# Completion waits around the GpSimd instructions that work on part of the partitions (mask constants, V ones columns, first-block mask repair) in a raw-Bass pre-LN block: windowed attention, then an FFN with token-derived weight updates

A Trainium2 kernel in raw Bass, reviewed for correctness before it was run.

## The reference

~~~python
import numpy as np
import jax
import jax.numpy as jnp
def _softmax(x, axis=-1):
    return jax.nn.softmax(x, axis=axis)
def _gelu(x):
    return jax.nn.gelu(x, approximate=True)
def _silu(x):
    return jax.nn.silu(x)
def _sigmoid(x):
    return jax.nn.sigmoid(x)
def _layernorm(x, axis=-1, eps=1e-05):
    m = jnp.mean(x, axis=axis, keepdims=True)
    v = jnp.var(x, axis=axis, keepdims=True)
    return (x - m) / jnp.sqrt(v + eps)
def _scatter_add(tgt, idx, src, axis=0):
    return tgt.at[idx].add(src)
def _segment_sum(src, seg, n):
    return jax.ops.segment_sum(src, seg, n)
kernel_name = 'mk_seq_preln_d1_jaxref_r8_37098c'
def setup_inputs(seed: int=0):
    np.random.seed(seed)
    _w = jnp.asarray
    def _L0_attn_setup():
        import jax, jax.numpy as jnp
        import numpy as np
        D_MODEL = 128
        N_HEADS = 16
        WINDOW = 32
        SEQ = 512
        BATCH = 1
        NEG_INF = -1e+30
        key = jax.random.key(seed)
        ks = jax.random.split(key, 5)
        scale = 0.02
        inp = {'x': jax.random.normal(ks[0], (BATCH, SEQ, D_MODEL), jnp.float32)}
        for i, name in enumerate(['Wq', 'Wk', 'Wv', 'Wo']):
            inp[name] = jax.random.normal(ks[1 + i], (D_MODEL, D_MODEL), jnp.float32) * scale
        for name in ['bq', 'bk', 'bv', 'bo']:
            inp[name] = jnp.zeros((D_MODEL,), jnp.float32)
        return inp
    _L0_attn_in = _L0_attn_setup()
    def _L0_ffn_setup():
        import jax, jax.numpy as jnp
        import numpy as np
        LORA_DIM = 16
        LORA_TOKEN_INDEX = 1
        B, S, D, H = (4, 256, 128, 512)
        key = jax.random.key(seed)
        ks = jax.random.split(key, 6)
        x = jax.random.normal(ks[0], (B, S, D), dtype=jnp.float32)
        W1 = jax.random.normal(ks[1], (H, D), dtype=jnp.float32) * 0.02
        b1 = jnp.zeros((H,), dtype=jnp.float32)
        W2 = jax.random.normal(ks[2], (D, H), dtype=jnp.float32) * 0.02
        b2 = jnp.zeros((D,), dtype=jnp.float32)
        scale = jnp.asarray(0.001, dtype=jnp.float32)
        return {'x': x, 'W1': W1, 'b1': b1, 'W2': W2, 'b2': b2, 'scale': scale}
    _L0_ffn_in = _L0_ffn_setup()
    _d = {'L0_attn_x': _L0_attn_in['x'], 'L0_attn_Wq': _L0_attn_in['Wq'], 'L0_attn_bq': _L0_attn_in['bq'], 'L0_attn_Wk': _L0_attn_in['Wk'], 'L0_attn_bk': _L0_attn_in['bk'], 'L0_attn_Wv': _L0_attn_in['Wv'], 'L0_attn_bv': _L0_attn_in['bv'], 'L0_attn_Wo': _L0_attn_in['Wo'], 'L0_attn_bo': _L0_attn_in['bo'], 'L0_ffn_W1': _L0_ffn_in['W1'], 'L0_ffn_b1': _L0_ffn_in['b1'], 'L0_ffn_W2': _L0_ffn_in['W2'], 'L0_ffn_b2': _L0_ffn_in['b2'], 'L0_ffn_scale': _L0_ffn_in['scale']}
    _x0 = _d['L0_attn_x']
    _d['L0_attn_x'] = jax.random.normal(jax.random.fold_in(jax.random.key(seed), 1), (1, 2048, 128), dtype=_x0.dtype)
    del _x0
    return _d
def reference(L0_attn_x, L0_attn_Wq, L0_attn_bq, L0_attn_Wk, L0_attn_bk, L0_attn_Wv, L0_attn_bv, L0_attn_Wo, L0_attn_bo, L0_ffn_W1, L0_ffn_b1, L0_ffn_W2, L0_ffn_b2, L0_ffn_scale):
    def _L0_attn_ref(x, Wq, bq, Wk, bk, Wv, bv, Wo, bo):
        import jax, jax.numpy as jnp
        import numpy as np
        D_MODEL = 128
        N_HEADS = 16
        WINDOW = 32
        SEQ = 512
        BATCH = 1
        NEG_INF = -1e+30
        B, S, D = x.shape
        H = N_HEADS
        hd = D // H
        q = (x @ Wq + bq).reshape(B, S, H, hd).transpose(0, 2, 1, 3)
        k = (x @ Wk + bk).reshape(B, S, H, hd).transpose(0, 2, 1, 3)
        v = (x @ Wv + bv).reshape(B, S, H, hd).transpose(0, 2, 1, 3)
        scale = 1.0 / jnp.sqrt(jnp.asarray(hd, x.dtype))
        scores = jnp.einsum('bhqd,bhkd->bhqk', q, k) * scale
        i = jnp.arange(S)[:, None]
        j = jnp.arange(S)[None, :]
        allowed = (j <= i) & (i - j < WINDOW)
        scores = jnp.where(allowed, scores, NEG_INF)
        attn = jax.nn.softmax(scores, axis=-1)
        out = jnp.einsum('bhqk,bhkd->bhqd', attn, v)
        out = out.transpose(0, 2, 1, 3).reshape(B, S, D)
        return out @ Wo + bo
    def _L0_ffn_ref(x, W1, b1, W2, b2, scale):
        import jax, jax.numpy as jnp
        import numpy as np
        LORA_DIM = 16
        LORA_TOKEN_INDEX = 1
        B, S, D, H = (4, 256, 128, 512)
        Bx, Sx, Dx = x.shape
        Hx = W1.shape[0]
        lt = jax.lax.dynamic_slice_in_dim(x, LORA_TOKEN_INDEX, LORA_DIM, axis=1)
        even = lt[:, ::2, :]
        odd = lt[:, 1::2, :]
        m1 = (even[:, :4, :, None] * odd[:, :4, None, :]).reshape(Bx, Hx, Dx)
        m2 = (even[:, 4:, :, None] * odd[:, 4:, None, :]).reshape(Bx, Dx, Hx)
        h = jnp.einsum('bsd,hd->bsh', x, W1) + scale * jnp.einsum('bsd,bhd->bsh', x, m1) + b1
        h = jax.nn.gelu(h, approximate=False)
        out = jnp.einsum('bsh,oh->bso', h, W2) + scale * jnp.einsum('bsh,boh->bso', h, m2) + b2
        return out
    x = L0_attn_x
    x = x + _L0_attn_ref(_layernorm(x, axis=-1), L0_attn_Wq, L0_attn_bq, L0_attn_Wk, L0_attn_bk, L0_attn_Wv, L0_attn_bv, L0_attn_Wo, L0_attn_bo)
    x = x + _L0_ffn_ref(_layernorm(x, axis=-1), L0_ffn_W1, L0_ffn_b1, L0_ffn_W2, L0_ffn_b2, L0_ffn_scale)
    return x
_drawn_inputs = setup_inputs
def setup_inputs(seed=0):
    import zlib
    import numpy as np
    out = dict(_drawn_inputs(seed))
    spreads = {'L0_attn_bq': (0.0, 0.8),
     'L0_attn_bk': (0.0, 0.8),
     'L0_attn_bv': (0.0, 0.383),
     'L0_attn_bo': (0.0, 0.1),
     'L0_ffn_b1': (0.0, 0.323),
     'L0_ffn_b2': (0.0, 0.1)}
    factors = {'L0_attn_Wq': 8.0, 'L0_attn_Wk': 8.0, 'L0_attn_Wv': 6.297}
    for name, (base, spread) in spreads.items():
        noise = np.random.default_rng([zlib.crc32(name.encode()), seed]).standard_normal(out[name].shape)
        drawn = base * np.exp(spread * noise) if base else spread * noise
        out[name] = jnp.asarray(drawn.astype(out[name].dtype))
    for name, factor in factors.items():
        out[name] = (out[name] * factor).astype(out[name].dtype)
    return out
~~~

## The kernel before

This version failed with a data race:

~~~text
RaceCondition: Serialization hazard (Pool instruction with Q7 core 4 reading SBUF partitions 64-79 then Pool instruction with Q7 core 0 reading SBUF partitions 64-79): the earlier instruction is Pool instruction #10 and engine Pool is only synchronized with Pool instructions through #7 when the current instruction issues; two Q7 cores both reading, or both writing, the same 16 SBUF partitions at the same time can corrupt data and hang the Pool engine (seen on trn2 hardware). Make the Pool engine wait for the earlier instruction's completion before it issues the current one.
Earlier instruction:
I-223 :  PL TensorScalarAffineSelect out=[dt.bfloat16@ident_bf_set:[[128, 128], [1, 128]]] in=[R[Pool_zero], dt.float32@ones_set:[[128, 128], [1, 128]]] base=0 pattern=[[-1, 128]] channel_multiplier=1 compare_op=AluOpType.is_equal fill_value=nan  update:S[consts]++1
Current instruction:
I-224 :  PL TensorScalarAffineSelect out=[dt.bfloat16@band_set+4096:[[64, 32], [1, 32]]] in=[R[Pool_val_-246811958_225], dt.bfloat16@band_set+4096:[[64, 32], [1, 32]]] base=0 pattern=[[-1, 32]] channel_multiplier=1 compare_op=AluOpType.is_ge fill_value=nan  update:S[consts]++1
~~~

~~~python
from contextlib import ExitStack
import concourse.bass as bass
from concourse import mybir
from concourse.alu_op_type import AluOpType as ALU
ACT = mybir.ActivationFunctionType
F32 = mybir.dt.float32
BF16 = mybir.dt.bfloat16
U32 = mybir.dt.uint32
AX = mybir.AxisListType
P = 128
D = 128
HEADS, HD = 16, 8
GH = 4
NG = HEADS // GH
WIN = 32
CHUNK = 256
BLOCKS = CHUNK // WIN
TILES = CHUNK // P
UNITS = 4
UB = BLOCKS // UNITS
KW = CHUNK + WIN
VC = GH * HD + GH
NEG = -1e30
EPS = 1e-5
HID = 512
HC = HID // P
LORA_AT = 1
FT = 4
FC = FT * P
def block_kernel(nc, x, Wq, bq, Wk, bk, Wv, bv, Wo, bo, W1, b1, W2, b2, scale, out):
    S = x.shape[1]
    NT = S // P
    NCH = S // CHUNK
    SUPER = NCH // 2
    SU = 2 * UNITS
    NU = SUPER * SU
    NF = S // FC
    x_t = x.rearrange("a (t p) d -> p (a t) d", p=P)
    out_t = out.rearrange("a (t p) d -> p (a t) d", p=P)
    with ExitStack() as ctx:
        def sb(name, shape, dt=F32):
            return ctx.enter_context(nc.sbuf_tensor(name, shape, dt))
        def two(name, shape, dt=F32):
            return [sb(f"{name}{i}", shape, dt) for i in range(2)]
        def bank(name):
            return ctx.enter_context(nc.psum_tensor(name, [P, 512], F32))
        def sem(name):
            return ctx.enter_context(nc.semaphore(name))
        x_sb = sb("x_sb", [P, NT, D])
        x_bo = sb("x_bo", [P, NT, D])
        x1 = sb("x1", [P, NT, D])
        wq, wk, wv, wo = (sb(n, [P, D]) for n in ("wq", "wk", "wv", "wo"))
        w1 = sb("w1", [P, HC, D])
        w2 = sb("w2", [P, HID])
        w1T = sb("w1T", [P, HID])
        w2T = sb("w2T", [P, HC, D])
        bqc, bkc, bvc, scale_c = (sb(n, [P, 1]) for n in ("bqc", "bkc", "bvc", "scale_c"))
        b1c = sb("b1c", [P, HC])
        bo_row, b2_row = (sb(n, [P, D]) for n in ("bo_row", "b2_row"))
        ident = sb("ident", [P, P])
        ident_bf = sb("ident_bf", [P, P], BF16)
        shift = sb("shift", [P, P])
        pick = sb("pick", [P, 2 * HC])
        ones = sb("ones", [P, P])
        half = sb("half", [P, NT])
        band = sb("band", [P, 2, WIN], BF16)
        stats1 = sb("stats1", [P, NT, 6])
        mv1 = sb("mv1", [P, NT, 2])
        var1 = sb("var1", [P, NT])
        rstd1 = sb("rstd1", [P, NT])
        xn = two("xn", [P, TILES, D])
        xT = two("xT", [P, CHUNK])
        rest = sb("rest", [P, 2, CHUNK])
        q_parts = two("q_parts", [P, 3, CHUNK], BF16)
        k_parts = two("k_parts", [P, 3, KW], BF16)
        QA = two("QA", [P, NG, GH, CHUNK], BF16)
        QB = two("QB", [P, NG, GH, CHUNK], BF16)
        KA = two("KA", [P, NG, KW], BF16)
        KB = two("KB", [P, NG, KW], BF16)
        V = two("V", [P, BLOCKS + 1, NG, VC])
        rowmax = two("rowmax", [P, UB * NG])
        centred = two("centred", [P, UB * NG, 2 * WIN])
        probs = two("probs", [P, UB * NG * 2 * WIN])
        probsT = two("probsT", [P, UB, NG, 2, WIN])
        rden = sb("rden", [P, NG, GH])
        att = two("att", [P, D])
        attT = sb("attT", [P, P])
        stats2 = sb("stats2", [P, 6])
        mv2_tile = sb("mv2_tile", [P, 2])
        mv2 = sb("mv2", [P, NT, 2])
        var2 = sb("var2", [P, NT])
        rstd2 = sb("rstd2", [P, NT])
        xn2 = two("xn2", [P, FT, D])
        x2T = two("x2T", [P, FC])
        pair1 = sb("pair1", [P, HC, D])
        pair2 = sb("pair2", [P, HC, HC, D // HC])
        hidden = two("hidden", [P, HC, FC])
        y = two("y", [P, FT, D])
        bank_s = [bank("bank_s0"), bank("bank_s1")]
        bank_o = [bank("bank_o0"), bank("bank_o1")]
        bank_t, bank_qk, bank_v, bank_w = (bank(n) for n in ("bank_t", "bank_qk", "bank_v", "bank_w"))
        qa_scr, qb_scr, ka_scr, kb_scr = (
            [nc.dram_tensor(f"{n}_scr{i}", (P, parts, width), BF16).ap() for i in range(2)]
            for n, parts, width in (("qa", 4, CHUNK), ("qb", 2, CHUNK), ("ka", 4, KW), ("kb", 2, KW)))
        x_first, x_rest, w_in = sem("x_first"), sem("x_rest"), sem("w_in")
        consts, zeroed, q_zeroed, mask_set = sem("consts"), sem("zeroed"), sem("q_zeroed"), sem("mask_set")
        zeroed_v, mask_v = sem("zeroed_v"), sem("mask_v")
        wT_ps, wT_sb = sem("wT_ps"), sem("wT_sb")
        dve_ln, var1_done, rstd1_done, xn_done = (sem(n) for n in ("dve_ln", "var1_done", "rstd1_done", "xn_done"))
        xT_ps, xT_done, qk_ps, v_ps = (sem(n) for n in ("xT_ps", "xT_done", "qk_ps", "v_ps"))
        high_done, rest_done, mid_done, parts_done = (sem(n) for n in ("high_done", "rest_done", "mid_done", "parts_done"))
        scr_in = [sem("scr_in0"), sem("scr_in1")]
        stacked = [sem("stacked0"), sem("stacked1")]
        v_done, v_set, x_bo_done = sem("v_done"), sem("v_set"), sem("x_bo_done")
        s_ps, max_done, centred_done, probs_done, probsT_done, pv_ps = (
            sem(n) for n in ("s_ps", "max_done", "centred_done", "probs_done", "probsT_done", "pv_ps"))
        rden_done, att_done, attT_ps, attT_done, wo_ps, x1_done, st2_done, ag2_done, mv2_done = (
            sem(n) for n in ("rden_done", "att_done", "attT_ps", "attT_done", "wo_ps", "x1_done", "st2_done", "ag2_done", "mv2_done"))
        var2_done, rstd2_done, xn2_done, x2T_ps, x2T_done = (
            sem(n) for n in ("var2_done", "rstd2_done", "xn2_done", "x2T_ps", "x2T_done"))
        even_ps, pairs_done, update_ps, weff_done = (
            sem(n) for n in ("even_ps", "pairs_done", "update_ps", "weff_done"))
        h_ps, hidden_done, y_ps, x1b_done, y_done, stored = (
            sem(n) for n in ("h_ps", "hidden_done", "y_ps", "x1b_done", "y_done", "stored"))
        N_W = 16
        SCR = 6 * 16
        STACKS = 10 * 16
        def ge(eng, s, value):
            if not isinstance(value, int) or value > 0:
                eng.wait_ge(s, value)
        def by_query(bank_):
            return bank_[:, 0:CHUNK].rearrange("p (n q) -> p q n", q=WIN)
        def turns(eng, body):
            body(0)
            with eng.Fori(1, SUPER - 1) as turn:
                body(turn)
            body(SUPER - 1)
        def is_last(turn):
            return isinstance(turn, int) and turn == SUPER - 1
        block = ctx.enter_context(nc.Block())
        @block.sync
        def _(sp):
            sp.dma_start(x_sb[:, 0:TILES], x_t[:, 0:TILES]).then_inc(x_first, 16)
            for dst, src in ((wq[:], Wq), (wk[:], Wk), (wv[:], Wv)):
                sp.dma_start(dst, src).then_inc(w_in, 16)
            for dst, src in ((bqc, bq), (bkc, bk), (bvc, bv)):
                sp.dma_start(dst[:], src.rearrange("(p a) -> p a", a=1)).then_inc(w_in, 16)
            sp.dma_start(x_sb[:, TILES:], x_t[:, TILES:]).then_inc(x_rest, 16)
            sp.dma_start(bo_row[:], bo.partition_broadcast(P)).then_inc(w_in, 16)
            sp.dma_start(wo[:], Wo).then_inc(w_in, 16)
            sp.dma_start(w1[:], W1.rearrange("(c p) d -> p c d", p=P)).then_inc(w_in, 16)
            sp.dma_start(w2[:], W2).then_inc(w_in, 16)
            for c in range(HC):
                sp.dma_start(b1c[:, c:c + 1], b1[c * P:(c + 1) * P].rearrange("(p a) -> p a", a=1)).then_inc(w_in, 16)
            sp.dma_start(b2_row[:], b2.partition_broadcast(P)).then_inc(w_in, 16)
            sp.dma_start(scale_c[:], scale.partition_broadcast(P)).then_inc(w_in, 16)
            def restack(turn, b):
                c = 2 * turn + b
                sp.wait_ge(parts_done, c + 1)
                for rep in range(2):
                    sp.dma_start(qa_scr[b][:, rep::2], q_parts[b][:, 0:2]).then_inc(scr_in[b], 16)
                    sp.dma_start(ka_scr[b][:, 2 * rep:2 * rep + 2], k_parts[b][:, 1:3]).then_inc(scr_in[b], 16)
                sp.dma_start(qb_scr[b], q_parts[b][:, 0::2]).then_inc(scr_in[b], 16)
                sp.dma_start(kb_scr[b], k_parts[b][:, 0::2]).then_inc(scr_in[b], 16)
                if isinstance(turn, int) and turn == 0:
                    sp.wait_ge(q_zeroed, 1 + b)
                ge(sp, s_ps, UNITS * (c - 1))
                sp.wait_ge(scr_in[b], SCR * turn + SCR)
                sp.dma_start(KA[b][:], ka_scr[b].rearrange("(g r) c t -> (r c) g t", g=NG)).then_inc(stacked[b], 16)
                sp.dma_start(KB[b][0:64], kb_scr[b].rearrange("(g r) c t -> (r c) g t", g=NG)).then_inc(stacked[b], 16)
                for hh in range(GH):
                    for q, scr, n in ((QA, qa_scr, 4), (QB, qb_scr, 2)):
                        rows = scr[b].rearrange("(g h r) c t -> h (r c) g t", g=NG, h=GH)[hh]
                        sp.dma_start(q[b][n * HD * hh:n * HD * (hh + 1), :, hh, :], rows).then_inc(stacked[b], 16)
            def body(turn):
                restack(turn, 0)
                restack(turn, 1)
            turns(sp, body)
            for f in range(NF):
                sp.wait_ge(y_done, f + 1)
                sp.dma_start(out_t[:, f * FT:(f + 1) * FT], y[f % 2][:]).then_inc(stored, 16)
            sp.wait_ge(stored, 16 * NF)
        @block.gpsimd
        def _(pool):
            nc.gpsimd.memset(ones[:], 1.0).then_inc(zeroed, 1)
            nc.gpsimd.memset(half[:], -0.5).then_inc(zeroed, 1)
            nc.gpsimd.memset(band[:], 0.0).then_inc(zeroed, 1)
            pool.wait_ge(zeroed, 3)
            nc.gpsimd.affine_select(out=ident[:], in_=ones[:], compare_op=ALU.is_equal, fill=0.0, base=0,
                                    pattern=[[-1, P]], channel_multiplier=1).then_inc(consts, 1)
            nc.gpsimd.affine_select(out=ident_bf[:], in_=ones[:], compare_op=ALU.is_equal, fill=0.0, base=0,
                                    pattern=[[-1, P]], channel_multiplier=1).then_inc(consts, 1)
            for r in (64, 96):
                nc.gpsimd.affine_select(out=band[r:r + WIN, 0], in_=band[r:r + WIN, 0], compare_op=ALU.is_ge, fill=NEG,
                                        base=0, pattern=[[-1, WIN]], channel_multiplier=1).then_inc(consts, 1)
                nc.gpsimd.affine_select(out=band[r:r + WIN, 1], in_=band[r:r + WIN, 1], compare_op=ALU.is_gt, fill=NEG,
                                        base=0, pattern=[[1, WIN]], channel_multiplier=-1).then_inc(consts, 1)
            nc.gpsimd.affine_select(out=shift[:], in_=ones[:], compare_op=ALU.is_equal, fill=0.0, base=1,
                                    pattern=[[-1, P]], channel_multiplier=1).then_inc(consts, 1)
            nc.gpsimd.affine_select(out=pick[:], in_=ones[:, 0:2 * HC], compare_op=ALU.is_equal, fill=0.0,
                                    base=-(LORA_AT + 1), pattern=[[-2, 2 * HC]],
                                    channel_multiplier=1).then_inc(consts, 1)
            def ln1_rstd(n, t0, t1):
                pool.wait_ge(var1_done, n)
                nc.gpsimd.tensor_tensor(rstd1[:, t0:t1], var1[:, t0:t1], half[:, t0:t1], ALU.pow).then_inc(rstd1_done, 1)
            def parts(turn, b):
                c = 2 * turn + b
                pool.wait_ge(mid_done, 2 * c + 2)
                nc.gpsimd.tensor_tensor(q_parts[b][:, 2], rest[:, 0], q_parts[b][:, 1], ALU.subtract)
                nc.gpsimd.tensor_tensor(k_parts[b][:, 0, WIN:], rest[:, 1], k_parts[b][:, 1, WIN:], ALU.subtract)
                if isinstance(c, int) and c == 0:
                    nc.gpsimd.memset(k_parts[0][:, :, 0:WIN], 0.0).then_inc(parts_done, 1)
                else:
                    nc.gpsimd.tensor_copy(k_parts[b][:, :, 0:WIN], k_parts[1 - b][:, :, CHUNK:KW]).then_inc(parts_done, 1)
            pool.wait_ge(consts, 8)
            ln1_rstd(1, 0, TILES)
            for b in range(2):
                nc.gpsimd.memset(V[b][:], 0.0).then_inc(zeroed, 1)
                pool.wait_ge(zeroed, 4 + b)
                for hh in range(GH):
                    nc.gpsimd.memset(V[b][hh * WIN:(hh + 1) * WIN, :, :, GH * HD + hh:GH * HD + hh + 1],
                                     1.0).then_inc(v_set, 1)
            parts(0, 0)
            ln1_rstd(2, TILES, NT)
            pool.wait_ge(w_in, 16 * N_W)
            pool.wait_ge(x_rest, 16)
            nc.gpsimd.tensor_tensor(x_bo[:], x_sb[:], bo_row[:].unsqueeze(1).to_broadcast([P, NT, D]),
                                    ALU.add).then_inc(x_bo_done, 1)
            def body(turn):
                for b in range(2):
                    c = 2 * turn + b
                    last = is_last(turn)
                    if not (last and b == 1):
                        parts(turn if b == 0 else turn + 1, 1 - b)
                        if isinstance(turn, int) and turn == 0 and b == 1:
                            pool.wait_ge(s_ps, UNITS)
                            nc.gpsimd.tensor_copy(
                                KB[0][64:96, :, 0:WIN],
                                band[64:96, 1:2].to_broadcast([WIN, NG, WIN])).then_inc(mask_set, 1)
            turns(pool, body)
            pool.wait_ge(var2_done, 1)
            nc.gpsimd.tensor_tensor(rstd2[:], var2[:], half[:], ALU.pow).then_inc(rstd2_done, 1)
            nc.gpsimd.tensor_tensor(x_bo[:], x1[:], b2_row[:].unsqueeze(1).to_broadcast([P, NT, D]),
                                    ALU.add).then_inc(x1b_done, 1)
        @block.tensor
        def _(pe):
            pe.wait_ge(consts, 8)
            pe.wait_ge(w_in, 16 * N_W)
            for c in range(HC):
                nc.tensor.transpose(bank_s[0][:, c * P:(c + 1) * P], w1[:, c], ident[:])
            for c in range(HC):
                mm = nc.tensor.transpose(bank_s[1][:, c * P:(c + 1) * P], w2[:, c * P:(c + 1) * P], ident[:])
            mm.then_inc(wT_ps, 1)
            def turn_x(c, b):
                pe.wait_ge(xn_done, c + 1)
                ge(pe, xT_done, c)
                for t in range(TILES):
                    mm = nc.tensor.transpose(bank_t[:, t * P:(t + 1) * P], xn[b][:, t], ident[:])
                mm.then_inc(xT_ps, 1)
            def project(c, b):
                pe.wait_ge(xT_done, c + 1)
                ge(pe, rest_done, c)
                nc.tensor.matmul(bank_qk[:, 0:CHUNK], wq[:], xT[b][:], start=True, stop=True)
                nc.tensor.matmul(bank_qk[:, CHUNK:], wk[:], xT[b][:], start=True, stop=True).then_inc(qk_ps, 1)
                ge(pe, v_done, c)
                for t in range(TILES):
                    mm = nc.tensor.matmul(bank_v[:, t * D:(t + 1) * D], xT[b][:, t * P:(t + 1) * P], wv[:],
                                          start=True, stop=True)
                mm.then_inc(v_ps, 1)
            def scores(turn, s):
                k, b, u = SU * turn + s, s // UNITS, s % UNITS
                if u == 0:
                    pe.wait_ge(stacked[b], STACKS * turn + STACKS)
                    if b == 0 and not (isinstance(turn, int) and turn == 0):
                        pe.wait_ge(mask_set, 1)
                ge(pe, centred_done, k - 1)
                for i in range(UB):
                    j = UB * u + i
                    for g in range(NG):
                        dst = bank_s[s % 2][:, (i * NG + g) * 2 * WIN:(i * NG + g + 1) * 2 * WIN]
                        nc.tensor.matmul(dst, QA[b][:, g].rearrange("p h t -> p (h t)")[:, j::BLOCKS],
                                         KA[b][:, g, j * WIN:(j + 2) * WIN], start=True, stop=False)
                        mm = nc.tensor.matmul(dst, QB[b][:, g].rearrange("p h t -> p (h t)")[:, j::BLOCKS],
                                              KB[b][:, g, j * WIN:(j + 2) * WIN], start=False, stop=True)
                mm.then_inc(s_ps, 1)
            def values(turn, s):
                k, b, u = SU * turn + s, s // UNITS, s % UNITS
                if u == 0:
                    c = 2 * turn + b
                    pe.wait_ge(v_done, c + 1)
                if s % 2 == 0:
                    ge(pe, att_done, (SU // 2) * turn + s // 2 - 1)
                pe.wait_ge(probsT_done, k + 1)
                o = bank_o[(s // 2) % 2]
                for i in range(UB):
                    j = UB * u + i
                    q = j % (P // WIN)
                    for g in range(NG):
                        for w in range(2):
                            mm = nc.tensor.matmul(o[q * WIN:(q + 1) * WIN, g * VC:(g + 1) * VC],
                                                  probsT[s % 2][:, i, g, w, :], V[b][:, j + w, g, :],
                                                  start=(w == 0), stop=(w == 1))
                mm.then_inc(pv_ps, 1)
            def turn_att(tile, odd):
                pe.wait_ge(att_done, tile + 1)
                ge(pe, x1_done, tile)
                nc.tensor.transpose(bank_w[:, 0:P], att[odd][:], ident[:]).then_inc(attT_ps, 1)
            def out_proj(tile):
                pe.wait_ge(attT_done, tile + 1)
                nc.tensor.matmul(bank_w[:, P:2 * P], attT[:], wo[:], start=True, stop=True).then_inc(wo_ps, 1)
            def step(turn, s, last):
                b, u = s // UNITS, s % UNITS
                first = isinstance(turn, int) and turn == 0
                tiles = SU // 2
                if s < SU:
                    scores(turn, s)
                    c = 2 * turn + b
                    if not (last and b == 1):
                        if u == 0:
                            turn_x(c + 1, 1 - b)
                        if u == 1:
                            project(c + 1, 1 - b)
                if not (first and s < 2) and s < SU + 2:
                    values(turn if s >= 2 else turn - 1, (s - 2) % SU)
                if s % 2 == 0 and not (first and s < 4):
                    turn_att(tiles * turn + s // 2 - 2, (s // 2) % 2)
                if s % 2 == 1 and not (first and s < 5):
                    out_proj(tiles * turn + (s - 1) // 2 - 2)
            pe.wait_ge(x_first, 16)
            turn_x(0, 0)
            project(0, 0)
            def body(turn):
                last = is_last(turn)
                if isinstance(turn, int) and turn == 0:
                    pe.wait_ge(wT_sb, 2)
                for s in range(SU):
                    step(turn, s, last)
            turns(pe, body)
            for s in range(SU, SU + 4):
                step(SUPER - 1, s, True)
            def turn_x2(f):
                pe.wait_ge(xn2_done, f + 1)
                ge(pe, x2T_done, f)
                for t in range(FT):
                    mm = nc.tensor.transpose(bank_t[:, t * P:(t + 1) * P], xn2[f % 2][:, t], ident[:])
                mm.then_inc(x2T_ps, 1)
            turn_x2(0)
            nc.tensor.matmul(bank_qk[:, 0:D], shift[:], xn2[0][:, 0], start=True, stop=True).then_inc(even_ps, 1)
            pe.wait_ge(pairs_done, 2 * HC)
            nc.tensor.matmul(bank_v[:], xn2[0][:, 0], pair1[:].rearrange("p t d -> p (t d)"),
                             start=True, stop=True)
            nc.tensor.matmul(bank_w[:], xn2[0][:, 0], pair2[:].rearrange("p c t i -> p (c t i)"),
                             start=True, stop=True).then_inc(update_ps, 1)
            bank_h = [bank_s[0], bank_s[1], bank_o[0], bank_o[1]]
            bank_y = [bank_qk, bank_v]
            pe.wait_ge(weff_done, 2)
            def up(f):
                pe.wait_ge(x2T_done, f + 1)
                for c in range(HC):
                    ge(pe, hidden_done, HC * (f - 1) + c + 1)
                    nc.tensor.matmul(bank_h[c][:], w1T[:, c * P:(c + 1) * P], x2T[f % 2][:],
                                     start=True, stop=True).then_inc(h_ps, 1)
            def down(f):
                pe.wait_ge(hidden_done, HC * (f + 1))
                ge(pe, y_done, f - 1)
                for t in range(FT):
                    for c in range(HC):
                        mm = nc.tensor.matmul(bank_y[f % 2][:, t * D:(t + 1) * D],
                                              hidden[f % 2][:, c, t * P:(t + 1) * P], w2T[:, c],
                                              start=(c == 0), stop=(c == HC - 1))
                mm.then_inc(y_ps, 1)
            for f in range(NF + 1):
                if f < NF:
                    up(f)
                    if f + 1 < NF:
                        turn_x2(f + 1)
                if f >= 1:
                    down(f - 1)
        @block.scalar
        def _(act):
            def ident_act(dst, src, **kw):
                return nc.scalar.activation(dst, src, ACT.Identity, **kw)
            def copy_xT(c, b):
                act.wait_ge(xT_ps, c + 1)
                ge(act, v_ps, c - 1)
                ident_act(xT[b][:], bank_t[:, 0:CHUNK]).then_inc(xT_done, 1)
            def high(turn, b):
                c = 2 * turn + b
                act.wait_ge(qk_ps, c + 1)
                if not (isinstance(turn, int) and turn == 0):
                    act.wait_ge(scr_in[b], SCR * turn)
                ge(act, parts_done, c)
                ident_act(q_parts[b][:, 0].rearrange("p (q n) -> p q n", q=WIN), by_query(bank_qk), bias=bqc[:])
                ident_act(k_parts[b][:, 2, WIN:], bank_qk[:, CHUNK:], bias=bkc[:]).then_inc(high_done, 1)
            def spread_v(turn, b, half_):
                c = 2 * turn + b
                if half_ == 0:
                    act.wait_ge(v_ps, c + 1)
                    ge(act, pv_ps, UNITS * (c - 1))
                    if isinstance(turn, int) and turn == 0:
                        act.wait_ge(v_set, GH * (b + 1))
                    if not (isinstance(turn, int) and turn == 0 and b == 0):
                        act.wait_ge(v_done, c)
                        ident_act(V[b][:, 0], V[1 - b][:, BLOCKS])
                blocks = P // WIN
                for q in range(2 * half_, 2 * half_ + 2):
                    for hh in range(GH):
                        dst = V[b][hh * WIN:(hh + 1) * WIN, 1 + q::blocks, :, hh * HD:(hh + 1) * HD]
                        src = bank_v[q * WIN:(q + 1) * WIN, 0:TILES * D].rearrange(
                            "p (t g h d) -> p t g h d", t=TILES, g=NG, h=GH)[:, :, :, hh]
                        cp = ident_act(dst, src)
                if half_ == 1:
                    cp.then_inc(v_done, 1)
            def softmax_exp(turn, s):
                k = SU * turn + s
                act.wait_ge(centred_done, k + 1)
                ge(act, probsT_done, k - 1)
                nc.scalar.activation(probs[s % 2][:], centred[s % 2][:].rearrange("p a k -> p (a k)"), ACT.Exp,
                                     scale=float(HD) ** -0.5).then_inc(probs_done, 1)
            def copy_attT(tile):
                act.wait_ge(attT_ps, tile + 1)
                ge(act, wo_ps, tile)
                ident_act(attT[:], bank_w[:, 0:P], bias=bvc[:]).then_inc(attT_done, 1)
            act.wait_ge(wT_ps, 1)
            ident_act(w1T[:], bank_s[0][:]).then_inc(wT_sb, 1)
            ident_act(w2T[:].rearrange("p c o -> p (c o)"), bank_s[1][:]).then_inc(wT_sb, 1)
            copy_xT(0, 0)
            high(0, 0)
            spread_v(0, 0, 0)
            spread_v(0, 0, 1)
            def step(turn, s, last):
                b, u = s // UNITS, s % UNITS
                first = isinstance(turn, int) and turn == 0
                if s < SU:
                    c = 2 * turn + b
                    more = not (last and b == 1)
                    nxt = (turn if b == 0 else turn + 1, 1 - b)
                    if more and u == 1:
                        copy_xT(c + 1, 1 - b)
                    softmax_exp(turn, s)
                    if more and u == 1:
                        high(*nxt)
                    if more and u >= 2:
                        spread_v(*nxt, u - 2)
                if s % 2 == 1 and not (first and s < 5):
                    copy_attT((SU // 2) * turn + (s - 1) // 2 - 2)
            def body(turn):
                for s in range(SU):
                    step(turn, s, is_last(turn))
            turns(act, body)
            for s in range(SU, SU + 4):
                step(SUPER - 1, s, True)
            bank_h = [bank_s[0], bank_s[1], bank_o[0], bank_o[1]]
            for f in range(NF):
                ge(act, y_ps, f - 1)
                for c in range(HC):
                    act.wait_ge(h_ps, HC * f + c + 1)
                    nc.scalar.activation(hidden[f % 2][:, c], bank_h[c][:], ACT.Gelu,
                                         bias=b1c[:, c:c + 1]).then_inc(hidden_done, 1)
        @block.vector
        def _(dve):
            for b in range(2):
                for q in (QA, QB):
                    nc.vector.memset(q[b][:].rearrange("p g h t -> p (g h t)").bitcast(U32), 0).then_inc(zeroed_v, 1)
            def ln1_var(t0, t1):
                for t in range(t0, t1):
                    nc.vector.bn_stats(stats1[:, t], x_sb[:, t]).then_inc(dve_ln, 1)
                dve.wait_ge(dve_ln, t0 + t1)
                for t in range(t0, t1):
                    nc.vector.bn_aggr(mv1[:, t], stats1[:, t]).then_inc(dve_ln, 1)
                dve.wait_ge(dve_ln, 2 * t1)
                nc.vector.tensor_scalar(var1[:, t0:t1], mv1[:, t0:t1, 1], EPS, None, ALU.add).then_inc(var1_done, 1)
            def ln1_norm(c, b):
                ge(dve, xT_ps, c - 1)
                for t in range(TILES):
                    i = TILES * c + t
                    n = nc.vector.tensor_scalar(xn[b][:, t], x_sb[:, i], mv1[:, i, 0:1],
                                                rstd1[:, bass.ds(i, 1)], ALU.subtract, ALU.mult)
                n.then_inc(xn_done, 1)
            def split_rest(c, b):
                dve.wait_ge(high_done, c + 1)
                ge(dve, parts_done, c)
                nc.vector.scalar_tensor_tensor(rest[:, 0].rearrange("p (q n) -> p q n", q=WIN), by_query(bank_qk), bqc[:],
                                               q_parts[b][:, 0].rearrange("p (q n) -> p q n", q=WIN),
                                               ALU.add, ALU.subtract)
                nc.vector.scalar_tensor_tensor(rest[:, 1], bank_qk[:, CHUNK:], bkc[:], k_parts[b][:, 2, WIN:],
                                               ALU.add, ALU.subtract).then_inc(rest_done, 1)
                dve.wait_ge(rest_done, c + 1)
                nc.vector.tensor_copy(q_parts[b][:, 1], rest[:, 0]).then_inc(mid_done, 1)
                nc.vector.tensor_copy(k_parts[b][:, 1, WIN:], rest[:, 1]).then_inc(mid_done, 1)
            def row_max(turn, s):
                k = SU * turn + s
                dve.wait_ge(s_ps, k + 1)
                nc.vector.tensor_reduce(rowmax[s % 2][:], bank_s[s % 2][:].rearrange("p (a k) -> p a k", k=2 * WIN),
                                        AX.X, ALU.max).then_inc(max_done, 1)
            def centre(turn, s):
                k = SU * turn + s
                dve.wait_ge(max_done, k + 1)
                ge(dve, probs_done, k - 1)
                nc.vector.tensor_tensor(centred[s % 2][:], bank_s[s % 2][:].rearrange("p (a k) -> p a k", k=2 * WIN),
                                        rowmax[s % 2][:].unsqueeze(2).to_broadcast([P, UB * NG, 2 * WIN]),
                                        ALU.subtract).then_inc(centred_done, 1)
            def turn_probs(turn, s):
                k = SU * turn + s
                dve.wait_ge(probs_done, k + 1)
                ge(dve, pv_ps, k - 1)
                nc.vector.transpose(probsT[s % 2][:].rearrange("p i g w q -> p (i g w q)"),
                                    probs[s % 2][:]).then_inc(probsT_done, 1)
            def normalise(tile, odd):
                o = bank_o[odd][:, 0:NG * VC].rearrange("p (g c) -> p g c", g=NG)
                dve.wait_ge(pv_ps, 2 * tile + 2)
                nc.vector.reciprocal(rden[:], o[:, :, GH * HD:]).then_inc(rden_done, 1)
                dve.wait_ge(rden_done, tile + 1)
                ge(dve, attT_ps, tile - 1)
                nc.vector.tensor_tensor(att[odd][:].rearrange("p (g h d) -> p g h d", g=NG, h=GH),
                                        o[:, :, 0:GH * HD].rearrange("p g (h d) -> p g h d", h=GH),
                                        rden[:].unsqueeze(3).to_broadcast([P, NG, GH, HD]),
                                        ALU.mult).then_inc(att_done, 1)
            def residual(tile):
                dve.wait_ge(wo_ps, tile + 1)
                nc.vector.tensor_tensor(x1[:, tile], bank_w[:, P:2 * P], x_bo[:, tile], ALU.add).then_inc(x1_done, 1)
            dve.wait_ge(x_first, 16)
            ln1_var(0, TILES)
            dve.wait_ge(consts, 8)
            dve.wait_ge(zeroed_v, 4)
            for b in range(2):
                qb = QB[b][:].rearrange("p g h (q n e) -> p (g h) n e q", e=2, q=WIN)
                for e in range(2):
                    r = 64 + 32 * e
                    nc.vector.tensor_copy(qb[r:r + WIN, :, :, e], ident_bf[r:r + WIN, r:r + WIN].unsqueeze(1)
                                          .unsqueeze(1).to_broadcast([WIN, NG * GH, BLOCKS // 2, WIN]))
                    for g in range(NG):
                        blocks = KB[b][r:r + WIN, g].rearrange("p (n q) -> p n q", q=WIN)
                        nc.vector.tensor_copy(blocks[:, 1 - e::2], band[r:r + WIN, 0:1].to_broadcast(
                            [WIN, len(range(1 - e, BLOCKS + 1, 2)), WIN]))
                        cp = nc.vector.tensor_copy(blocks[:, e::2], band[r:r + WIN, 1:2].to_broadcast(
                            [WIN, len(range(e, BLOCKS + 1, 2)), WIN]))
                if b == 0:
                    cp.then_inc(mask_v, 1)
                    dve.wait_ge(mask_v, 1)
                    nc.vector.memset(KB[0][64:96, :, 0:WIN], NEG).then_inc(q_zeroed, 1)
                else:
                    cp.then_inc(q_zeroed, 1)
            dve.wait_ge(rstd1_done, 1)
            ln1_norm(0, 0)
            dve.wait_ge(x_rest, 16)
            ln1_var(TILES, NT)
            split_rest(0, 0)
            dve.wait_ge(rstd1_done, 2)
            ln1_norm(1, 1)
            dve.wait_ge(x_bo_done, 1)
            def step(turn, s, last):
                b, u = s // UNITS, s % UNITS
                first = isinstance(turn, int) and turn == 0
                tiles = SU // 2
                tile = tiles * turn + (s - 1) // 2 - 3
                rows = s % 2 == 1 and not (first and s < 7)
                if rows:
                    dve.wait_ge(x1_done, tile + 1)
                if s < SU:
                    row_max(turn, s)
                if rows:
                    nc.vector.bn_stats(stats2[:], x1[:, tile]).then_inc(st2_done, 1)
                    dve.wait_ge(st2_done, tile + 1)
                if not (first and s < 1) and s < SU + 1:
                    turn_probs(turn if s >= 1 else turn - 1, (s - 1) % SU)
                if rows:
                    nc.vector.bn_aggr(mv2_tile[:], stats2[:]).then_inc(ag2_done, 1)
                    dve.wait_ge(ag2_done, tile + 1)
                if s < SU:
                    centre(turn, s)
                if rows:
                    nc.vector.tensor_copy(mv2[:, tile], mv2_tile[:]).then_inc(mv2_done, 1)
                if s % 2 == 0 and not (first and s < 4) and s < SU + 4:
                    normalise(tiles * turn + s // 2 - 2, (s // 2) % 2)
                if s % 2 == 0 and not (first and s < 6):
                    residual(tiles * turn + s // 2 - 3)
                if s < SU:
                    c = 2 * turn + b
                    if not last and u == 3:
                        ln1_norm(c + 2, b)
                    if not (last and b == 1) and u == 2:
                        split_rest(c + 1, 1 - b)
            def body(turn):
                for s in range(SU):
                    step(turn, s, is_last(turn))
            turns(dve, body)
            for s in range(SU, SU + 6):
                step(SUPER - 1, s, True)
            dve.wait_ge(mv2_done, NT)
            nc.vector.tensor_scalar(var2[:], mv2[:, :, 1], EPS, None, ALU.add).then_inc(var2_done, 1)
            dve.wait_ge(rstd2_done, 1)
            def ln2_norm(f):
                ge(dve, x2T_ps, f - 1)
                for t in range(FT):
                    i = FT * f + t
                    n = nc.vector.tensor_scalar(xn2[f % 2][:, t], x1[:, i], mv2[:, i, 0:1], rstd2[:, i:i + 1],
                                                ALU.subtract, ALU.mult)
                n.then_inc(xn2_done, 1)
            def copy_x2T(f):
                dve.wait_ge(x2T_ps, f + 1)
                ge(dve, h_ps, HC * (f - 1))
                nc.vector.tensor_copy(x2T[f % 2][:], bank_t[:]).then_inc(x2T_done, 1)
            ln2_norm(0)
            ln2_norm(1)
            dve.wait_ge(even_ps, 1)
            for t in range(HC):
                nc.vector.tensor_scalar(pair1[:, t], bank_qk[:, 0:D], pick[:, t:t + 1], None,
                                        ALU.mult).then_inc(pairs_done, 1)
            for t in range(HC):
                nc.vector.tensor_scalar(pair2[:, :, t], bank_qk[:, 0:D].rearrange("p (i c) -> p c i", c=HC),
                                        pick[:, HC + t:HC + t + 1], None, ALU.mult).then_inc(pairs_done, 1)
            copy_x2T(0)
            dve.wait_ge(update_ps, 1)
            nc.vector.scalar_tensor_tensor(w1T[:], bank_v[:], scale_c[:], w1T[:], ALU.mult,
                                           ALU.add).then_inc(weff_done, 1)
            w2T_flat = w2T[:].rearrange("p c o -> p (c o)")
            nc.vector.scalar_tensor_tensor(w2T_flat, bank_w[:], scale_c[:], w2T_flat, ALU.mult,
                                           ALU.add).then_inc(weff_done, 1)
            bank_y = [bank_qk, bank_v]
            dve.wait_ge(x1b_done, 1)
            for f in range(NF):
                if f + 1 < NF:
                    copy_x2T(f + 1)
                if f + 2 < NF:
                    ln2_norm(f + 2)
                dve.wait_ge(y_ps, f + 1)
                ge(dve, stored, 16 * (f - 1))
                nc.vector.tensor_tensor(y[f % 2][:].rearrange("p t d -> p (t d)"), bank_y[f % 2][:],
                                        x_bo[:, f * FT:(f + 1) * FT].rearrange("p t d -> p (t d)"),
                                        ALU.add).then_inc(y_done, 1)
_INS = ["L0_attn_x", "L0_attn_Wq", "L0_attn_bq", "L0_attn_Wk", "L0_attn_bk", "L0_attn_Wv", "L0_attn_bv",
        "L0_attn_Wo", "L0_attn_bo", "L0_ffn_W1", "L0_ffn_b1", "L0_ffn_W2", "L0_ffn_b2", "L0_ffn_scale"]
def kernel(**inputs):
    import numpy as _np
    import concourse.bacc as _bacc
    from concourse import mybir as _mybir
    from concourse.bass_utils import run_bass_kernel_spmd as _run
    nc = _bacc.Bacc("TRN2", target_bir_lowering=False, num_devices=1)
    arrays, args = {}, []
    for name in _INS:
        a = _np.ascontiguousarray(inputs[name])
        if a.ndim == 0:
            a = a.reshape(1)
        arrays[f"in_{name}_dram"] = a
        args.append(nc.dram_tensor(f"in_{name}_dram", a.shape, _mybir.dt.from_np(a.dtype), kind="ExternalInput").ap())
    shape = inputs["L0_attn_x"].shape
    args.append(nc.dram_tensor("out_0_dram", shape, F32, kind="ExternalOutput").ap())
    block_kernel(nc, *args)
    r = _run(nc, [arrays], core_ids=[0])
    return r.results[0]["out_0_dram"]
~~~

## The change

The change orders every GpSimd instruction that covers only 32 partitions against the full-width GpSimd instructions before and after it, so two Q7 cores never serve the same 16 partitions at once. It adds waits on `consts`, `v_set`, `parts_done` and `mask_set`, all of them semaphores that the GpSimd instructions already increment. The arithmetic, layouts and the schedule of the other engines stay as they were.

~~~diff
--- before.py
+++ after.py
@@ -189,13 +189,15 @@
             nc.gpsimd.affine_select(out=ident[:], in_=ones[:], compare_op=ALU.is_equal, fill=0.0, base=0,
                                     pattern=[[-1, P]], channel_multiplier=1).then_inc(consts, 1)
             nc.gpsimd.affine_select(out=ident_bf[:], in_=ones[:], compare_op=ALU.is_equal, fill=0.0, base=0,
                                     pattern=[[-1, P]], channel_multiplier=1).then_inc(consts, 1)
-            for r in (64, 96):
+            for i, r in enumerate((64, 96)):
+                pool.wait_ge(consts, 2 + 2 * i)
                 nc.gpsimd.affine_select(out=band[r:r + WIN, 0], in_=band[r:r + WIN, 0], compare_op=ALU.is_ge, fill=NEG,
                                         base=0, pattern=[[-1, WIN]], channel_multiplier=1).then_inc(consts, 1)
                 nc.gpsimd.affine_select(out=band[r:r + WIN, 1], in_=band[r:r + WIN, 1], compare_op=ALU.is_gt, fill=NEG,
                                         base=0, pattern=[[1, WIN]], channel_multiplier=-1).then_inc(consts, 1)
+            pool.wait_ge(consts, 6)
             nc.gpsimd.affine_select(out=shift[:], in_=ones[:], compare_op=ALU.is_equal, fill=0.0, base=1,
                                     pattern=[[-1, P]], channel_multiplier=1).then_inc(consts, 1)
             nc.gpsimd.affine_select(out=pick[:], in_=ones[:, 0:2 * HC], compare_op=ALU.is_equal, fill=0.0,
                                     base=-(LORA_AT + 1), pattern=[[-2, 2 * HC]],
@@ -217,10 +219,12 @@
             for b in range(2):
                 nc.gpsimd.memset(V[b][:], 0.0).then_inc(zeroed, 1)
                 pool.wait_ge(zeroed, 4 + b)
                 for hh in range(GH):
+                    ge(pool, v_set, GH * b + hh)
                     nc.gpsimd.memset(V[b][hh * WIN:(hh + 1) * WIN, :, :, GH * HD + hh:GH * HD + hh + 1],
                                      1.0).then_inc(v_set, 1)
+                pool.wait_ge(v_set, GH * (b + 1))
             parts(0, 0)
             ln1_rstd(2, TILES, NT)
             pool.wait_ge(w_in, 16 * N_W)
             pool.wait_ge(x_rest, 16)
@@ -233,11 +237,13 @@
                     if not (last and b == 1):
                         parts(turn if b == 0 else turn + 1, 1 - b)
                         if isinstance(turn, int) and turn == 0 and b == 1:
                             pool.wait_ge(s_ps, UNITS)
+                            pool.wait_ge(parts_done, 3)
                             nc.gpsimd.tensor_copy(
                                 KB[0][64:96, :, 0:WIN],
                                 band[64:96, 1:2].to_broadcast([WIN, NG, WIN])).then_inc(mask_set, 1)
+                            pool.wait_ge(mask_set, 1)
             turns(pool, body)
             pool.wait_ge(var2_done, 1)
             nc.gpsimd.tensor_tensor(rstd2[:], var2[:], half[:], ALU.pow).then_inc(rstd2_done, 1)
             nc.gpsimd.tensor_tensor(x_bo[:], x1[:], b2_row[:].unsqueeze(1).to_broadcast([P, NT, D]),
~~~

## The check

The check is the build for the chip, then a run in the instruction-level simulator with its race detector on. The run must end, and the outputs must be finite and agree with the reference within bounds. The ways it can end:

A. it passes
B. a data race: two accesses to the same memory (SBUF, PSUM or DRAM) that nothing orders, a PSUM bank conflict among them
C. a semaphore race: a wait that different increments can meet, or an increment or clear that is not ordered with a wait and can change what the wait sees
D. deadlock or hang: instructions wait on each other for ever, whether the build finds the cycle, the simulator stops, or the run times out
E. NaN or inf turns up in an output or on the way
F. wrong values: finite, but they differ from the reference by more than the check allows
G. a read of memory that was never written or still holds another tile's data, or an access out of bounds
H. the build refuses the kernel: no space, an operand or instruction that the hardware rules do not allow, or a check of the builder such as low-precision accumulation
I. the chip stops the program with an error

## The review, before the run

**Pool core hazard.**
- Band masks: `ident` and `ident_bf` bring `consts` to 2, and `pool.wait_ge(consts, 2 + 2 * i)` waits for 2 before r=64. The r=64 pair runs on the same cores and partitions. The wait is for 4 before r=96, then `pool.wait_ge(consts, 6)` precedes `shift`.
- V ones: the full memset is waited by `zeroed` 4 + b. `ge(pool, v_set, GH * b + hh)` then waits 0..3 and 4..7, and `pool.wait_ge(v_set, GH * (b + 1))` closes at 4 and 8 before the next full-width instruction.
- Mask repair: turn 0, b=1 comes after `parts(1, 0)`, the third `parts_done`, so the wait for 3 is exact. `pool.wait_ge(mask_set, 1)` closes it before the loop.
- Every other Pool instruction spans 128 partitions from 0.

**Deadlock from the new waits.** Each waits for an increment already issued by Pool itself. `s_ps >= 4` needs only chunk 0's scores, and PE needs `mask_set` only from turn 1.

**Counts.** `w_in` is 16 DMAs, `SCR` 6, `STACKS` 10, `consts` 8, `pairs_done` 8, `dve_ln` 4/18/32. The tail steps SU..SU+3 (PE, ACT) and SU..SU+5 (DVE) finish tiles 13 to 15, and `mv2_done` reaches 16.

**Reuse in the attention loop.**
- `q_parts`/`k_parts`: `high` waits `scr_in[b]` at SCR*turn and `parts_done` c, which covers the DMA reads and the carry copy.
- DRAM scratch: PE saw `stacked[b]` for c-2 before `project(c)`, and that reaches SP through `qk_ps`, `high_done`, `mid_done`, `parts_done`.
- QA/KA/QB/KB: `ge(sp, s_ps, UNITS * (c - 1))`.
- `bank_s`: `centred_done` k-1. `bank_o`: `att_done`. `bank_w`: `x1_done` and `attT_done` alternate. `bank_qk`: `rest_done`, itself after `high_done`. `bank_v`: `v_done`.
- `V[b]`: `pv_ps` 4(c-1); the carry from `V[1 - b]` waits `v_done` c.
- Single-buffered `rden`, `stats2` and `mv2_tile` have waits on later DVE increments between uses.

**Reuse in the FFN.** `xn2[0]` is overwritten by `ln2_norm(2)` only after `update_ps`. `hidden`, `x2T` and `bank_y` each have a two-back wait, and `bank_h` has a one-back wait.

**Initialisation and layout.** KB rows 0..63 come from DMA and 64..127 from masks over all nine blocks. QA and QB are zeroed before the diagonal DMAs through `q_zeroed`. Query block j of parity e meets `band[:, 1]` on key block j and `band[:, 0]` on j+1, giving w > q and w <= q, the reference window. `shift` puts token p-1 on row p and `pick` selects p = 2+2k, so the pair products match m1. The (c t i) order matches the reshaped m2.

**PSUM written bits.** The Trainium skill (PSUM) says a first matmul clears a whole bank times the quadrants written. Groups here finish before the next starts in that bank and quadrant, so nothing is lost.

**Numerics.** The three-part bf16 split keeps all but the smallest products. Masked scores near -1e30 become zero after the exponential, and each row keeps its own key.

**Least trusted place.** `ge(dve, stored, 16 * (f - 1))` guards `y[f % 2]`. At f=2 it waits for 16 while the stores of f=0 and f=1 may both be in flight on that semaphore. At f=3 it waits for 32 with three issued. The Trainium skill (DMA: Bandwidth & Descriptors) says such increments can mix and completion is not FIFO per issuing engine. Everywhere else DMA waits ask for the full total, and `scr_in` and `stacked` are split by buffer. If the detector treats stores on one queue as unordered, this is a semaphore race or a write race on `y`. Both stores are equal in size, leave from the same queue and are a whole FFN step apart, so ordered completion in the simulator is the more likely outcome.

A second, smaller doubt is whether `affine_select` counts channels from the start of its slice, as `base=0` at r=64 and r=96 assumes.

Chances: A 0.70, B 0.09, C 0.10, D 0.02, E 0.01, F 0.04, G 0.02, H 0.01, I 0.01.

Forecast: A

## The result

The version failed with a semaphore race.

~~~text
SemaphoreRace: DVE (I-2582) waits for semaphore $159 stored >= 16, which can be met by SP (I-208) (incremented it to 16) and also by SP (I-210) (incremented it to 32): on hardware the wait may pass after either.
~~~

## The repair

A later version passed the same check. Against the failing version:

~~~diff
--- before.py
+++ after.py
@@ -120,8 +120,9 @@
             sem(n) for n in ("var2_done", "rstd2_done", "xn2_done", "x2T_ps", "x2T_done"))
         even_ps, pairs_done, update_ps, weff_done = (
             sem(n) for n in ("even_ps", "pairs_done", "update_ps", "weff_done"))
-        h_ps, hidden_done, y_ps, x1b_done, y_done, stored = (
-            sem(n) for n in ("h_ps", "hidden_done", "y_ps", "x1b_done", "y_done", "stored"))
+        h_ps, hidden_done, y_ps, x1b_done, y_done = (
+            sem(n) for n in ("h_ps", "hidden_done", "y_ps", "x1b_done", "y_done"))
+        stored = [sem("stored0"), sem("stored1")]
         N_W = 16
         SCR = 6 * 16
         STACKS = 10 * 16
@@ -178,8 +179,9 @@
             turns(sp, body)
             for f in range(NF):
                 sp.wait_ge(y_done, f + 1)
-                sp.dma_start(out_t[:, f * FT:(f + 1) * FT], y[f % 2][:]).then_inc(stored, 16)
-            sp.wait_ge(stored, 16 * NF)
+                sp.dma_start(out_t[:, f * FT:(f + 1) * FT], y[f % 2][:]).then_inc(stored[f % 2], 16)
+            for b in range(2):
+                sp.wait_ge(stored[b], 16 * NF // 2)
         @block.gpsimd
         def _(pool):
             nc.gpsimd.memset(ones[:], 1.0).then_inc(zeroed, 1)
@@ -631,7 +633,7 @@
                 if f + 2 < NF:
                     ln2_norm(f + 2)
                 dve.wait_ge(y_ps, f + 1)
-                ge(dve, stored, 16 * (f - 1))
+                ge(dve, stored[f % 2], 16 * (f // 2))
                 nc.vector.tensor_tensor(y[f % 2][:].rearrange("p t d -> p (t d)"), bank_y[f % 2][:],
                                         x_bo[:, f * FT:(f + 1) * FT].rearrange("p t d -> p (t d)"),
                                         ALU.add).then_inc(y_done, 1)
~~~

## Why

**The lines.** Every output store increments one semaphore: `sp.dma_start(out_t[:, f * FT:(f + 1) * FT], y[f % 2][:]).then_inc(stored, 16)`. Before rewriting `y[f % 2]`, the Vector engine asks for part of the sum: `ge(dve, stored, 16 * (f - 1))`. The wait is meant to say "the store of trip f-2 has finished", because that store read the same half of `y`.

**The arithmetic.** S is 2048 and FC is 512, so NF is 4. The wait values are -16 and 0 for f=0 and f=1, which `ge` skips, then 16 for f=2 and 32 for f=3. The value 16 in the message occurs only at f=2. I-208, which brings the count to 16, is therefore the store of f=0, and I-210, which brings it to 32, is the store of f=1.

**The order of events.**
1. The Vector engine writes `y[0]` at f=0, and `y_done` becomes 1. SP passes `sp.wait_ge(y_done, f + 1)` and issues the store of f=0.
2. The Vector engine writes `y[1]` at f=1 without waiting on `stored`, and `y_done` becomes 2. SP issues the store of f=1. Nothing between the two stores waits on `stored`.
3. The Vector engine reaches f=2 and waits for `stored` >= 16 while both stores may be in flight. Nothing orders their completions, so the count of 16 does not say which store supplied it. The tool reports exactly this pair.

At f=3 the wait for 32 has the same weakness, with the stores of f=0, f=1 and f=2 possibly issued. The message stops at f=2. The last wait, `sp.wait_ge(stored, 16 * NF)`, asks for 64, the sum of all four stores, and is unambiguous.

**Relation to the change.** The diff does not touch `stored`. The faulty lines are identical in the version before, which stopped earlier, on the Pool hazard. This run got past that hazard and met the older fault.

**The repair.** It makes `stored` two semaphores, one per half of `y`. The store increments `stored[f % 2]`, and the Vector engine waits with `ge(dve, stored[f % 2], 16 * (f // 2))`.
- At f=2 this is `stored[0]` >= 16. The only store that can have incremented it is f=0. The next one on that semaphore, f=2, needs `y_done` >= 3, and that increment comes from the instruction behind this very wait.
- At f=3 it is `stored[1]` >= 16, with only f=1 able to meet it.

Each semaphore therefore has at most one store in flight when it is waited on, so the repair cures the ordering and does not merely quiet the check. The new closing loop waits for `16 * NF // 2`, which is 32 on each semaphore, the full two stores. The declaration lines only create the pair. Every line of this repair belongs to the fault, and the Pool waits of the change stay unaltered in the version that passed.

**What is not settled.** No run shows `y` overwritten early or a wrong output from this version. Waiting for every store issued so far, `16 * f` from f=2 on, should also remove the ambiguity at the cost of the overlap; that is not run.

## On a chip

It could do harm on a chip: the Trainium skill (DMA: Bandwidth & Descriptors) says a store's 16 counts come from SDMA engines that finish independently, and that two DMAs in flight on one semaphore can satisfy a wait before the earlier one has landed, which was observed on trn2. Here the Vector engine could then overwrite part of `y[0]` while the store of f=0 still reads it, putting values of a later trip into those output rows. No chip run of this kernel is shown, and with the stores a trip apart the window may be narrow.

## The review in hindsight

The review found the right line and named the right letter as one of two alternatives, then forecast A with only 0.10 on C. The step that went wrong is: "Both stores are equal in size, leave from the same queue and are a whole FFN step apart, so ordered completion in the simulator is the more likely outcome."

That assumed the verdict depends on when the two completions happen in the simulation. The message speaks of which increments can meet the wait, and that is a question of ordering edges. The review had just cited that completion is not FIFO per issuing engine, so size, queue and spacing could not close the suspicion.

The code settled it before any run. SP issues the store of f=1 after `y_done` alone, and the Vector engine raises `y_done` to 2 before its f=2 wait, so two increments of 16 can be outstanding against a wait for 16. The review's own contrast pointed the same way: `scr_in` and `stacked` are split by buffer, while `stored` is not.

Its account of the new Pool waits holds up: they remain in the version that passed. So do the `affine_select` lines it doubted.

## What to carry to other kernels

For each semaphore that DMAs increment, list the DMAs that may be in flight at every wait. If the wait asks for less than the sum of those issued, it need not identify any one of them, even when all leave from one queue. Give a double-buffered store one semaphore per buffer, and check that the next increment of that semaphore can come only after the wait it might otherwise satisfy. When a change cures one race report, reread the untouched waits as well, because a run that stopped early has not vouched for the code behind it.
